# A change to a kernel

A Trainium2 kernel in raw Bass. Each change is traced through the code before it is run; then its result is given, and at the end why.

## The inputs

From the reference program:

~~~python
kernel_name = 'mk_decoder_preln_d1_seqx_r8_9a05ab'
~~~

The reference program's inputs, by name, type and shape:

~~~text
x: float32 [4, 256, 256]
ctx_512: float32 [4, 256, 64]
L0_attn_Wq: float32 [256, 1024]
L0_attn_Wk: float32 [256, 2048]
L0_attn_Wv: float32 [256, 2048]
L0_attn_Wb: float32 [256, 16]
L0_attn_Wa: float32 [256, 8]
L0_attn_A_log: float32 [8]
L0_attn_dt_bias: float32 [8]
L0_attn_conv_q_w: float32 [1024, 1, 4]
L0_attn_conv_k_w: float32 [2048, 1, 4]
L0_attn_conv_v_w: float32 [2048, 1, 4]
L0_attn_Wg: float32 [256, 1024]
L0_attn_norm_w: float32 [128]
L0_attn_Wo: float32 [1024, 256]
L0_xattn_Wq: float32 [64, 64]
L0_xattn_Wk: float32 [64, 64]
L0_xattn_gamma_raw: float32 []
L0_ffn_gate_w: float32 [8, 256]
L0_ffn_base_gate_up: float32 [256, 1408]
L0_ffn_base_down: float32 [704, 256]
L0_ffn_expert_gate_up: float32 [8, 256, 1408]
L0_ffn_expert_down: float32 [8, 704, 256]
~~~

## The kernel

This version passes the check below. Parts that the changes do not touch are left out, as marked.

~~~python
from contextlib import ExitStack
import numpy as np
import concourse.bass as bass
from concourse import mybir
F32 = mybir.dt.float32
ALU = mybir.AluOpType
ACT = mybir.ActivationFunctionType
P = 128
BATCH, SEQ, HID = 4, 256, 256
T = BATCH * SEQ
KT_H = HID // P
TT_N = T // P
HEADS, DH = 8, 128
STEPS = 64
CH = SEQ // STEPS
MU = 2 * STEPS
BC = BATCH * CH
NB = 32
BLOCKS = MU // NB
HALF = NB // 2
CONV = 4
EPS = 1e-5
CTX = 64
TOPK = int(SEQ * 0.3)
ROUNDS = -(-TOPK // 8)
LN_EXP = "natural_log_exp_and_others"
K_PROJ = 10
EXPERTS = 8
JOBS = 2 * T // P + EXPERTS - 1
SLOT_TILES = JOBS + JOBS % 2
# ... lines 31 to 52 left out
MASKS = mask_table()
MASK_AT = {}
# ... lines 55 to 58 left out
MASK_W = _at
def some(v):
    return not isinstance(v, int) or v > 0
class Head:
    def __init__(self, h, par, use):
        self.h, self.par, self.use = h, par, use
def run_heads(step):
    head = lambda h: Head(h, h % 2, h // 2) if 0 <= h < HEADS else None
    for s in range(HEADS + 3):
        step(head(s), head(s - 1), head(s - 2), head(s - 3))
def b_items():
    out = [("gram", b) for b in range(BATCH)]
    for b in range(BATCH):
        out += [("qk", b), ("vtok", b)]
    for kind in LEVEL_KINDS:
        if kind == "t64":
            out += [("kend", b) for b in range(BATCH)]
        out += [(kind, u) for u in range(2)]
    return out
LEVEL_KINDS = ("p32", "t32", "x32", "p64", "t64")
ITEMS = b_items()
B_ITEMS = len(ITEMS)
AT = {item: i for i, item in enumerate(ITEMS)}
QK_END = AT["qk", BATCH - 1] + 1
V_END = AT["vtok", BATCH - 1] + 1
PRE = 3 * BATCH
PER_HEAD = {k: sum(1 for kind, _ in ITEMS if kind == k) for k in dict(ITEMS)}
LEVEL_SLOT = {8: ("p32",), 9: ("t32",), 10: ("x32",), 11: ("p64",)}
def attention(nc, ctx, t, dram):
    sb, sem = t["sb"], t["sem"]
    masks = sb("masks", [P, MASK_W])
    def mask(name, rows=P):
        at, n = MASK_AT[name]
        return masks[0:rows, at:at + n]
    ident, ones = mask("ident"), mask("ones")
    eps, one = (mask("scal")[:, i:i + 1] for i in (3, 4))
# ... lines 95 to 137 left out
    TT = [sb(f"TT{i}", [P, BATCH, CH, MU]) for i in range(2)]
    X1 = sb("X1", [P, BC, STEPS])
    P32 = sb("P32", [P, BC, NB])
    XP = sb("XP", [P, BC, STEPS])
    blk = sb("blk", [P, NB, NB])
    inv = sb("inv", [P, HALF, NB])
    term = sb("term", [P, 136])
    a_blocks = nc.dram_tensor("a_blocks", (BC * BLOCKS * NB * NB,), F32, kind="Internal").ap()
    inverses = nc.dram_tensor("inverses", (BC * BLOCKS * NB * NB,), F32, kind="Internal").ap()
    R = sb("R", [P, BATCH, DH])
    U = R
    S = sb("S", [P, BATCH, DH])
# ... lines 150 to 153 left out
    zt = vraw[0:STEPS, 512:512 + 768].rearrange("p (i n) -> p i n", i=3)
    flat = [w[:, :, :, :].rearrange("p b c n -> p (b c n)") for w in (aT, TT[0], TT[1])]
    hT, kcT = flat[0][0:CTX, 0:T], flat[0][0:CTX, T:2 * T]
    qcT, ctok = flat[1][0:CTX, 0:T], flat[1][:, T:T + 512]
# ... lines 158 to 180 left out
    ctx_used = sem("ctx_used")
    sim_out = sem("sim_out")
    sim_in0 = sem("sim_in0")
    sim_in1 = sem("sim_in1")
# ... lines 185 to 201 left out
    silu_done = sem("silu_done")
# ... lines 203 to 214 left out
    qe_done = sem("qe_done")
# ... lines 216 to 224 left out
    tt_done = sem("tt_done")
    tt_zero = sem("tt_zero")
    zeros_done = sem("zeros_done")
    a_out = sem("a_out")
# ... lines 229 to 235 left out
    r_done = sem("r_done")
    u_mm = sem("u_mm")
    u_done = sem("u_done")
    o_mm = sem("o_mm")
    o_done = sem("o_done")
    s_mm = sem("s_mm")
    s_done = sem("s_done")
    osq_done = sem("osq_done")
    oss_mm = sem("oss_mm")
    kt_copied = sem("kt_copied")
    og_step = sem("og_step")
    wo_mm = sem("wo_mm")
    acc_done = sem("acc_done")
    t["acc_done"] = acc_done
    sim_in = [sim_in0, sim_in1]
    w_in = [w_in0, w_in1]
    wo_in = [wo_in0, wo_in1]
    raised = {"pe": [o_mm, oss_mm, u_mm, wo_mm], "dve": [acc_done, og_step], "act": [osq_done]}
    def raise_once(eng, who):
        for n in raised[who]:
            eng.sem_inc(n, 1)
    left = {"gram": at_done, "qk": qk_used, "kend": kend_done, "vtok": vtok_done, "p32": p32_done, "t32": t32_done, "x32": x32_done, "p64": p64_done, "t64": tt_done}
    def a_free(pe, kind, i, h):
        if kind == "decay":
            if i < 2:
                if some(h):
                    pe.wait_ge(sums_done, 6 * h - 1 + i)
            else:
                pe.wait_ge(dexp_done, 4 * h + i - 1)
        elif kind == "proj":
            if i < 2:
                pe.wait_ge(dexp_done, 4 * h + 3 + i)
            elif i < 7:
                pe.wait_ge(conv_step, 30 * h + 3 * i - 3)
            else:
                pe.wait_ge(conv_step, 30 * h + 3 * i)
        elif kind == "norm":
            if i == 0:
                pe.wait_ge(conv_step, 30 * h + 18)
            elif i < 4:
                pe.wait_ge(sums_done, 6 * h + i)
            elif some(h):
                pe.wait_ge(gate_done, 2 * h - 5 + i)
            elif i == 4:
                pe.wait_ge(conv_step, 30 * h + 30)
            else:
                pe.wait_ge(sums_done, 6 * h + 4)
        elif isinstance(h, int) and h == HEADS - 1:
            pe.wait_ge(sums_done, 6 * HEADS - 1 + i)
        elif i == 0:
            pe.wait_ge(conv_step, 30 * (h + 1) + 30)
        else:
            pe.wait_ge(sums_done, 6 * (h + 1) + 4)
    proj_bank = lambda p: p % 2 if p < 6 else 0
    norm_bank = lambda i: 1 if i < 4 else i % 2
    def b_free(pe, idx, h):
        if idx >= 4:
            kind, k = ITEMS[idx - 4]
            pe.wait_ge(left[kind], PER_HEAD[kind] * h + k + 1)
        elif not isinstance(h, int) or h > 0:
            kind, k = ITEMS[idx - 4 + B_ITEMS]
            pe.wait_ge(left[kind], PER_HEAD[kind] * (h - 1) + k + 1)
    def sync_program(sp):
        sp.dma_start(ctok.rearrange("p (n d) -> p n d", d=CTX),
                     dram["ctx"].rearrange("b s d -> (b s) d").rearrange("(n p) d -> p n d", p=P)).then_inc(ctx_in, 16)
        sp.dma_start(wqk[:, 0:CTX], dram["Wcq"]).then_inc(ctx_in, 16)
        sp.dma_start(wqk[:, CTX:2 * CTX], dram["Wck"]).then_inc(ctx_in, 16)
        sp.dma_start(masks[:, :], dram["masks"]).then_inc(masks_in, 16)
        sp.dma_start(acc[:, :, :], dram["x"].rearrange("b s d -> (b s) d").rearrange("(n p) d -> p n d", p=P)).then_inc(x_in, 16)
        sp.dma_start(wab[:, :, 0:16], dram["Wb"].rearrange("(k p) n -> p k n", p=P)).then_inc(small_in, 16)
        sp.dma_start(wab[:, :, 16:24], dram["Wa"].rearrange("(k p) n -> p k n", p=P)).then_inc(small_in, 16)
        sp.dma_start(rows[:, 0, :], dram["A_log"].rearrange("(a n) -> a n", a=1).to_broadcast([STEPS, HEADS])).then_inc(small_in, 16)
        sp.dma_start(rows[:, 1, :], dram["dt_bias"].rearrange("(a n) -> a n", a=1).to_broadcast([STEPS, HEADS])).then_inc(small_in, 16)
        for i, (w, j) in enumerate((("cq", 0), ("ck", 0), ("ck", 1), ("cv", 0), ("cv", 1))):
            src = dram[w].rearrange("(j h p) a k -> j p h (a k)", p=P, h=HEADS)[j]
            sp.dma_start(cw[:, :, i, :], src).then_inc(small_in, 16)
        sp.dma_start(normw[:, :], dram["norm_w"].rearrange("(p a) -> p a", a=1)).then_inc(small_in, 16)
        for i in range(4):
            if some(8 + i):
                sp.wait_ge(ctx_used, 8 + i)
            sp.dma_start(dram["sim"][2 * i:2 * i + 2].rearrange("n p m -> p n m"),
                         simout[:, i * 512:(i + 1) * 512].rearrange("p (n m) -> p n m", n=2)).then_inc(sim_out, 16)
        sp.wait_ge(sim_out, 64)
        diag = a_blocks.rearrange("(n q r i) -> q r n i", n=BC, q=BLOCKS, r=NB)
        blocks = a_blocks.rearrange("(p x) -> p x", x=NB * NB)
        solved = inverses.rearrange("(p r k i) -> k p r i", k=2, r=HALF, i=NB)
        back = inverses.rearrange("(n q r i) -> q r n i", n=BC, q=BLOCKS, r=NB)
        def gather(B):
            sp.wait_ge(at_done, 4 * B.h + 4)
            for q in range(BLOCKS):
                rows_ = slice(q * NB, (q + 1) * NB)
                sp.dma_start(diag[q], aT[rows_, :, :, rows_].rearrange("p b c n -> p (b c) n")).then_inc(a_out, 16)
            sp.wait_ge(a_out, 16 * BLOCKS * (B.h + 1))
            for k in range(2):
                sp.dma_start(blk[k * STEPS:(k + 1) * STEPS, :, :].rearrange("p r i -> p (r i)"), blocks).then_inc(blk_in, 16)
        def scatter(B):
            sp.wait_ge(inv_done, B.h + 1)
            for k in range(2):
                sp.dma_start(solved[k], inv[k * STEPS:(k + 1) * STEPS, :, :]).then_inc(inv_out, 16)
            sp.wait_ge(inv_out, 32 * (B.h + 1))
            if B.h < 2:
                sp.wait_ge(tt_zero, B.h + 1)
            else:
                sp.wait_ge(u_mm, 4 * (B.h - 1) + 1)
            for q in range(BLOCKS):
                rows_ = slice(q * NB, (q + 1) * NB)
                sp.dma_start(TT[B.par][rows_, :, :, rows_].rearrange("p b c n -> p (b c) n"), back[q]).then_inc(tt_in, 16)
        def step(A, B, C, E):
            if B:
                gather(B)
            if A:
                if A.h >= 2:
                    sp.wait_ge(topk_step, 2 * ROUNDS * (A.h - 1))
                sp.dma_start(simw[A.par][:, :], dram["sim"][A.h]).then_inc(sim_in[A.par], 16)
                if A.h >= 2:
                    sp.wait_ge(proj_done, K_PROJ * (A.h - 1))
                for i, (w, j) in enumerate((("Wq", 0), ("Wk", 0), ("Wk", 1), ("Wv", 0), ("Wv", 1))):
                    src = dram[w].rearrange("(k p) (j h n) -> p k j h n", p=P, n=DH, h=HEADS)[:, :, j, A.h, :]
                    sp.dma_start(wbuf[A.par][:, :, i, :], src).then_inc(w_in[A.par], 16)
            if B:
                scatter(B)
                if B.h >= 2:
                    sp.wait_ge(wo_mm, 4 * (B.h - 1) + 1)
                sp.dma_start(wg[B.par][:, :, :], dram["Wg"].rearrange("(k p) (h n) -> h p k n", p=P, n=DH)[B.h]).then_inc(wo_in[B.par], 16)
                sp.dma_start(wo[B.par][:, :], dram["Wo"].rearrange("(h p) n -> h p n", p=P)[B.h]).then_inc(wo_in[B.par], 16)
            if B and B.h == 0:
                sp.wait_ge(zero_done, 1)
                for m in range(SLOT_TILES):
                    sp.dma_start(dram["slots_x"][m], zero).then_inc(slots_zeroed, 16)
        run_heads(step)
    PROJ = [1, 2, 0, 3, 4]
    def context_products(pe):
        mm = nc.tensor.matmul
        pe.wait_ge(ctx_in, 48)
        for i in range(11):
            bank = bankC[i % 2]
            if some(i - 1):
                pe.wait_ge(ctx_used, i - 1)
            if i < 2:
                for k in range(4):
                    last = nc.tensor.transpose(bank[0:CTX, k * P:(k + 1) * P], ctok[:, (4 * i + k) * CTX:(4 * i + k + 1) * CTX], ident)
            elif i == 2:
                for k in range(2):
                    last = nc.tensor.transpose(bank[0:CTX, k * CTX:(k + 1) * CTX], wqk[:, k * CTX:(k + 1) * CTX], ident[0:CTX, 0:CTX])
            elif i < 7:
                pe.wait_ge(ctx_used, 3)
                w, half = (i - 3) // 2, (i - 3) % 2
                last = mm(bank[0:CTX, :], wqkT[:, w * CTX:(w + 1) * CTX], hT[:, half * 512:(half + 1) * 512], start=True, stop=True)
            else:
                pe.wait_ge(ctx_used, 7)
                for k in range(2):
                    n = 2 * (i - 7) + k
                    last = mm(bank[:, k * SEQ:(k + 1) * SEQ], qcT[:, n * P:(n + 1) * P],
                              kcT[:, n // 2 * SEQ:(n // 2 + 1) * SEQ], start=True, stop=True)
            last.then_inc(ctx_mm, 1)
    def context_copies(act):
        dst = [hT[:, 0:512], hT[:, 512:T], wqkT, qcT[:, 0:512], qcT[:, 512:T], kcT[:, 0:512], kcT[:, 512:T]] \
            + [simout[:, i * 512:(i + 1) * 512] for i in range(4)]
        for i, d in enumerate(dst):
            act.wait_ge(ctx_mm, i + 1)
            rows_, cols = d.shape[0], d.shape[1]
            nc.scalar.activation(d, bankC[i % 2][0:rows_, 0:cols], ACT.Copy).then_inc(ctx_used, 1)
    def tensor_program(pe):
        mm = nc.tensor.matmul
        raise_once(pe, "pe")
        pe.wait_ge(masks_in, 16)
        context_products(pe)
        for n in range(4):
            pe.wait_ge(xn_done, 2 * n + 2)
            for k in range(4):
                tile, kt = 2 * n + k // 2, k % 2
                last = nc.tensor.transpose(bankB[n][:, k * P:(k + 1) * P], xn[:, tile, kt * P:(kt + 1) * P], ident)
            last.then_inc(xnt_mm, 1)
        pe.wait_ge(small_in, 16 * 10)
        pe.wait_ge(xnt_done, 4)
        for bc in range(BC):
            for kt in range(KT_H):
                last = mm(bankA[0][0:STEPS, bc * 24:(bc + 1) * 24], xnT[:, kt, bc * STEPS:(bc + 1) * STEPS], wab[:, kt, :],
                          start=kt == 0, stop=kt == 1)
        last.then_inc(z_mm, 1)
        pe.wait_ge(g_done, 1)
        pe.wait_ge(beta_done, 1)
        gf = g_sb[:, :, :].rearrange("p h n -> p (h n)")
        for i, m in enumerate(("cum", "rest", "ones")):
            mm(bankA[1][:, i * P:(i + 1) * P], mask(m, STEPS), gf, start=True, stop=True)
        for i, m in enumerate(("even", "odd")):
            last = mm(bankA[1][:, 3 * P:4 * P], mask(m, STEPS), beta_sb[:, i, :, :].rearrange("p h n -> p (h n)"),
                      start=i == 0, stop=i == 1)
        last.then_inc(scal_mm, 1)
        pe.wait_ge(scal_done, 4)
        def proj(A, p):
            wblk = PROJ[p // 2]
            if p == 0:
                pe.wait_ge(w_in[A.par], 5 * 16 * (A.use + 1))
            a_free(pe, "proj", p, A.h)
            for kt in range(KT_H):
                last = mm(bankA[proj_bank(p)][:, :], wbuf[A.par][:, kt, wblk, :], xnT[:, kt, (p % 2) * 512:(p % 2 + 1) * 512],
                          start=kt == 0, stop=kt == 1)
            last.then_inc(proj_done, 1)
        def gates(B):
            pe.wait_ge(wo_in[B.par], 32 * (B.use + 1))
            for i in range(2):
                a_free(pe, "gate", i, B.h)
                for kt in range(KT_H):
                    last = mm(bankA[i][:, :], wg[B.par][:, kt, :], xnT[:, kt, i * 512:(i + 1) * 512], start=kt == 0, stop=kt == 1)
                last.then_inc(gate_mm, 1)
        def decays(A, these):
            pe.wait_ge(gm_done, A.h + 1)
            for i in these:
                a_free(pe, "decay", i, A.h)
                mm(bankA[i % 2][:, :], mask("rest" if i < 2 else "ones", STEPS),
                   gm[:, (i % 2) * 8:(i % 2 + 1) * 8, :].rearrange("p n t -> p (n t)"),
                   start=True, stop=True).then_inc(dmat_done, 1)
        def norm(A, i):
            pe.wait_ge(sq_done, 6 * A.h + i + 1)
            a_free(pe, "norm", i, A.h)
            for c in range(4):
                last = mm(bankA[norm_bank(i)][:, c:c + 1], sq[i % 2][:, c * P:(c + 1) * P], ones[:, 0:1], start=True, stop=True)
            last.then_inc(norm_mm, 1)
        def b_item(idx, B):
# ... lines 456 to 458 left out
            if kind in ("gram", "qk", "vtok", "kend"):
# ... lines 460 to 464 left out
                for c in range(CH):
                    out = bank[:, c * P:(c + 1) * P]
                    kc = kraw[:, (b * CH + c) * MU:(b * CH + c + 1) * MU]
                    if kind == "gram":
                        last = mm(out, kc, kc, start=True, stop=True)
                    elif kind == "qk":
                        at = (b * CH + c) * STEPS
                        last = mm(bank[:, c * STEPS:(c + 1) * STEPS], kc, qraw[:, at:at + STEPS], start=True, stop=True)
                    elif kind == "kend":
                        last = nc.tensor.transpose(out, kT[par][:, b, c, :], ident)
                    else:
# ... lines 476 to 479 left out
            if kind == "p32":
                pe.wait_ge(at_done, 4 * h + 2 * n + 2)
                pe.wait_ge(x1_done, 2 * h + 2)
            elif kind == "t32":
                pe.wait_ge(p32_done, 2 * h + n + 1)
            elif kind == "x32":
                pe.wait_ge(t32_done, 2 * h + n + 1)
            elif kind == "p64":
                pe.wait_ge(x32_done, 2 * h + n + 1)
            else:
                pe.wait_ge(p64_done, 2 * h + n + 1)
            for k in range(BC // 2):
                m = n * (BC // 2) + k
                a_m, t_m = aT[:, m // CH, m % CH, :], TT[par][:, m // CH, m % CH, :]
                cols = slice(k * STEPS, (k + 1) * STEPS)
                if kind == "p32":
                    last = mm(bank[:, cols], a_m, X1[:, m, :], start=True, stop=True)
                elif kind == "t32":
                    last = mm(bank[0:32, cols], P32[:, m, :], t_m.rearrange("p (g s c) -> p g s c", s=2, c=32)[:, :, 1, :], start=True, stop=True)
                elif kind == "x32":
                    last = nc.tensor.transpose(bank[0:64, cols], t_m[0:64, 0:64], ident[0:64, 0:64])
                elif kind == "p64":
                    last = mm(bank[64:128, cols], a_m[0:64, 64:128], XP[0:64, m, :], start=True, stop=True)
                else:
                    last = mm(bank[0:64, cols], XP[64:128, m, :], t_m[64:128, 64:128], start=True, stop=True)
            last.then_inc(b_mm, 1)
        def scan(C, slot):
# ... lines 507 to 514 left out
            if ph == 1:
                if c > 0:
                    if some(4 * h + c):
                        pe.wait_ge(o_done, 4 * h + c)
                elif not isinstance(h, int) or h > 0:
                    if some(4 * h):
                        pe.wait_ge(acc_done, 4 * h + 1)
                if c == 0:
                    pe.wait_ge(tt_done, 2 * h + 2)
                for b in range(BATCH):
                    if c > 0:
                        pe.wait_ge(r_done, 12 * h + 4 * (c - 1) + b + 1)
                    last = mm(bankC[1][:, b * P:(b + 1) * P], TT[par][:, b, c, :], R[:, b, :] if c else vtok[par][:, b, c, :],
                              start=True, stop=True)
                last.then_inc(u_mm, 1)
            if ph == 2:
                pe.wait_ge(u_done, 4 * h + c + 1)
# ... lines 532 to 543 left out
        def out_sums(C):
            pe.wait_ge(o_done, 4 * C.h + 4)
            pe.wait_ge(osq_done, C.h + 2)
            for n in range(TT_N):
                last = mm(bankC[0][:, n:n + 1], osq[:, n * P:(n + 1) * P], ones[:, 0:1], start=True, stop=True)
            last.then_inc(oss_mm, 1)
        def out_proj(C):
            pe.wait_ge(og_step, C.h + 2)
            pe.wait_ge(osums_done, C.h + 1)
            for n in range(4):
                if n >= 2:
                    if some(4 * C.h + n - 1):
                        pe.wait_ge(acc_done, 4 * C.h + n)
                for k in range(2):
                    tile = 2 * n + k
                    last = mm(bankC[n % 2][:, k * HID:(k + 1) * HID], og[:, tile * P:(tile + 1) * P], wo[C.par][:, :],
                              start=True, stop=True)
                last.then_inc(wo_mm, 1)
        def step(A, B, C, E):
            if B:
                for idx in range(PRE):
                    b_item(idx, B)
            if E:
                out_sums(E)
            if A:
                decays(A, (0, 1))
            if E:
                out_proj(E)
            for slot in range(12):
                if B:
                    for kind in LEVEL_SLOT.get(slot, ()):
                        for u in range(PER_HEAD[kind]):
                            b_item(AT[kind, u], B)
                if A and slot == 0:
                    decays(A, (2, 3))
                if C:
                    scan(C, slot)
                if A and slot < 10:
                    proj(A, slot)
                if B and slot == 10:
                    gates(B)
                if A and slot >= 6:
                    norm(A, slot - 6)
            if B:
                for idx in range(AT["kend", 0], B_ITEMS):
                    b_item(idx, B)
        run_heads(step)
    def scalar_program(act):
# ... lines 592 to 618 left out
        def evac(A, p):
            act.wait_ge(proj_done, K_PROJ * A.h + p + 1)
            if some(10 * A.h + p - 1):
                act.wait_ge(silu_done, 10 * A.h + p - 1)
            if p == 0:
                act.wait_ge(cwh_done, A.h + 1)
            cb = PROJ[p // 2]
            a(y[p % 2][:, :, :].rearrange("p b t -> p (b t)"), bankA[proj_bank(p)][:, :], ACT.Copy,
              scale=cwh[A.par][:, cb, 3:4]).then_inc(evac_done, 1)
# ... lines 628 to 645 left out
        def gates(B):
            if isinstance(B.h, int) and B.h == 0:
                act.wait_ge(slots_zeroed, 16 * SLOT_TILES)
            for i in range(2):
                if some(2 * B.h + 1 + i):
                    act.wait_ge(gate_mm, 2 * B.h + 1 + i)
                if not isinstance(B.h, int) or B.h >= 2:
                    act.wait_ge(og_step, B.h)
                a(gate[B.par][:, i * 512:(i + 1) * 512], bankA[i][:, :], ACT.Silu).then_inc(gate_done, 1)
        def decays(A, these):
            nc.scalar.preload_act_table_set(LN_EXP)
            for i in these:
                act.wait_ge(dmat_done, 4 * A.h + i + 1)
                if i == 0:
                    if some(4 * A.h):
                        act.wait_ge(at_done, 4 * A.h)
                if i == 2:
                    if some(2 * A.h):
                        act.wait_ge(qe_done, 2 * A.h)
                dst = (dx if i < 2 else ex)[:, (i % 2) * 8:(i % 2 + 1) * 8, :]
                a(dst.rearrange("p n t -> p (n t)"), bankA[i % 2][:, :], ACT.Exp).then_inc(dexp_done, 1)
        def square(A, i):
            if i >= 2:
                act.wait_ge(norm_mm, 6 * A.h + i - 1)
            if i == 0 and (not isinstance(A.h, int) or A.h >= 2):
                act.wait_ge(oss_mm, A.h - 1)
            act.wait_ge(silu_done, 10 * A.h + (4 if i < 4 else 6))
            src = kraw[:, i * 512:(i + 1) * 512] if i < 4 else qraw[:, (i - 4) * 512:(i - 3) * 512]
            a(sq[i % 2], src, ACT.Square).then_inc(sq_done, 1)
        def out_square(C, head):
            act.wait_ge(o_done, 4 * C.h + 4)
            act.wait_ge(oss_mm, C.h + 1)
            act.wait_ge(norm_mm, 6 * head + 6)
            a(osq[:, :], oT[:, :, :].rearrange("p b t -> p (b t)"), ACT.Square).then_inc(osq_done, 1)
        def keep_k(B):
            for b in range(BATCH):
                if b == 0:
                    act.wait_ge(silu_done, 10 * B.h + 10)
                if b == 0 and (not isinstance(B.h, int) or B.h >= 2):
                    act.wait_ge(ks_mm, 3 * (B.h - 1))
                    act.wait_ge(b_mm, B_ITEMS * (B.h - 1))
                a(kT[B.par][:, b, :, :].rearrange("p c n -> p (c n)"), kraw[:, b * 512:(b + 1) * 512], ACT.Copy).then_inc(kt_copied, 1)
        def copy_b(idx, B):
# ... lines 689 to 693 left out
            if kind == "vtok":
                b = n
                if b == 0:
                    act.wait_ge(kn_done, B.h + 1)
                    if B.h >= 2:
                        act.wait_ge(u_mm, 4 * (B.h - 1) + 1)
                for c in range(CH):
                    last = a(vtok[B.par][:, b, c, :], bank[:, c * P:(c + 1) * P], ACT.Copy, scale=kn[:, b * CH + c:b * CH + c + 1])
# ... lines 702 to 704 left out
            full = bank[:, :].rearrange("p (m c) -> p m c", c=STEPS)
            tt = TT[B.par][:, :, :, :].rearrange("p b c n -> p (b c) n")
            if kind == "p32":
                if B.h == 0:
                    act.wait_ge(zeros_done, 1)
                a(P32[32:64, ms, :], full[32:64, :, 0:32], ACT.Copy)
                a(P32[96:128, ms, :], full[96:128, :, 32:64], ACT.Copy).then_inc(p32_done, 1)
            elif kind == "t32":
                a(tt[0:32, ms, 32:64], full[0:32, :, 0:32], ACT.Copy)
                a(tt[64:96, ms, 96:128], full[0:32, :, 32:64], ACT.Copy).then_inc(t32_done, 1)
            elif kind == "x32":
                a(XP[0:64, ms, :], full[0:64, :, :], ACT.Copy).then_inc(x32_done, 1)
            elif kind == "p64":
                a(XP[64:128, ms, :], full[64:128, :, :], ACT.Copy).then_inc(p64_done, 1)
            else:
                a(tt[0:64, ms, 64:128], full[0:64, :, :], ACT.Copy).then_inc(tt_done, 1)
        def scan(C, slot):
            c, ph = slot // 3, slot % 3
            if ph == 2:
                act.wait_ge(o_mm, 4 * C.h + c + 2)
                if c == 0:
                    act.wait_ge(og_step, C.h + 1)
                    act.wait_ge(osq_done, C.h + 1)
                a(oT[:, :, c * STEPS:(c + 1) * STEPS], bankC[1][:, 0:BATCH * STEPS].rearrange("p (b t) -> p b t", b=BATCH),
                  ACT.Copy).then_inc(o_done, 1)
        def step(A, B, C, E):
            if B:
                for idx in range(PRE):
                    copy_b(idx, B)
            if A:
                decays(A, (0, 1))
            if B:
                keep_k(B)
            for slot in range(12):
                if B:
                    for kind in LEVEL_SLOT.get(slot, ()):
                        for u in range(PER_HEAD[kind]):
                            copy_b(AT[kind, u], B)
                if A and slot == 0:
                    decays(A, (2, 3))
                if C:
                    scan(C, slot)
                if A and slot < 10:
                    evac(A, slot)
                if A and 1 <= slot <= 10:
                    silu(A, slot - 1)
                if B and slot == 10:
                    gates(B)
                if A and 5 <= slot <= 10:
                    square(A, slot - 5)
            if B:
                for u in range(2):
                    copy_b(AT["t64", u], B)
            if C:
                out_square(C, A.h if A else HEADS - 1)
        run_heads(step)
    def vector_program(dve):
# ... lines 762 to 809 left out
        def topk(A, k):
            w = simw[A.par][:, :]
            if k == 2 * ROUNDS - 1:
                at = (TOPK - 1) % 8
                ins = v.tensor_copy(thr[:, A.h:A.h + 1], m8[:, at:at + 1])
            elif k % 2 == 0:
                ins = v.max(out=m8[:, :], in_=w)
            else:
                ins = v.match_replace(out=w, in_to_replace=m8[:, :], in_values=w, imm_value=-3.0e38)
            ins.then_inc(topk_step, 1)
        def norm_sum(A, i):
            dve.wait_ge(norm_mm, 6 * A.h + i + 1)
            bank = bankA[norm_bank(i)][:, 0:4]
            if i < 4:
                if i == 0 and some(A.h):
                    dve.wait_ge(kn_done, A.h)
                v.tensor_scalar(ksum[:, 4 * i:4 * i + 4], bank, 1e-24, None, ALU.max).then_inc(sums_done, 1)
            else:
                v.tensor_scalar(qn[:, :, (i - 4) * 4:(i - 3) * 4][:, A.h, :], bank, 1e-24, DH * EPS, ALU.max, ALU.mult).then_inc(sums_done, 1)
        def fold_beta(A):
            if some(A.h):
                dve.wait_ge(dm_done, 2 * A.h)
                dve.wait_ge(sh_done, A.h)
            dve.wait_ge(sums_done, 6 * A.h + 4)
            v.reciprocal(beta_n[:, :], ksum[:, :]).then_inc(beta_step, 1)
            dve.wait_ge(beta_step, 3 * A.h + 1)
            v.scalar_tensor_tensor(out=minus_beta[:, :], in0=beta_n[:, :], scalar=-1.0, in1=scal[:, :, 3, :][:, A.h, :], op0=ALU.mult,
                                   op1=ALU.mult).then_inc(beta_step, 1)
            dve.wait_ge(beta_step, 3 * A.h + 2)
            v.tensor_tensor(beta_n[:, :], beta_n[:, :], scal[:, :, 3, :][:, A.h, :], ALU.mult).then_inc(beta_step, 1)
        def evac_b(idx, B):
# ... lines 841 to 846 left out
            if kind == "gram":
                if b == 0:
                    dve.wait_ge(dm_done, 2 * B.h + 2)
                v.tensor_tensor(aT[:, b, :, :].rearrange("p c (t j) -> p (c t) j", j=2), bank.rearrange("p (t j) -> p t j", j=2),
                                dx[:, b * CH:(b + 1) * CH, :].rearrange("p c (n a) -> p (c n) a", a=1).to_broadcast([P, CH * STEPS, 2]),
                                ALU.mult).then_inc(at_done, 1)
            elif kind == "qk":
                if b == 0 and (not isinstance(B.h, int) or B.h >= 2):
                    if some(4 * (B.h - 1)):
# ... lines 856 to 864 left out
        def turn_blocks(B):
            dve.wait_ge(tt_in, 16 * BLOCKS * (B.h + 1))
            if B.h == 0:
                dve.wait_ge(zeros_done, 1)
            else:
                dve.wait_ge(b_mm, B_ITEMS * (B.h - 1) + AT["p32", 1] + 1)
            tt = TT[B.par][:, :, :, :].rearrange("p b c n -> p (b c) n")
            for g in range(2):
                rows_ = slice(2 * g * NB, (2 * g + 1) * NB)
                v.transpose(X1[rows_, :, g * NB:(g + 1) * NB], tt[rows_, :, rows_]).then_inc(x1_done, 1)
        def scan(C, slot):
            c, ph = slot // 3, slot % 3
# ... lines 877 to 884 left out
            if ph == 1:
                dve.wait_ge(u_mm, 4 * h + c + 2)
                if c == 0:
                    if some(4 * h):
# ... lines 889 to 900 left out
        def out_gate(C):
            dve.wait_ge(osq_done, C.h + 2)
            v.scalar_tensor_tensor(out=og[:, :], in0=oT[:, :, :].rearrange("p b t -> p (b t)"), scalar=normw[:, 0:1],
                                   in1=gate[C.par][:, :], op0=ALU.mult, op1=ALU.mult).then_inc(og_step, 1)
        def out_rms(E):
            dve.wait_ge(oss_mm, E.h + 2)
            v.scalar_tensor_tensor(out=factor[:, :], in0=bankC[0][:, 0:TT_N], scalar=1.0 / DH, in1=qn[:, E.h, :],
                                   op0=ALU.mult, op1=ALU.add).then_inc(osums_done, 1)
        def out_add(E):
            dve.wait_ge(factor_done, E.h + 1)
            for n in range(4):
                dve.wait_ge(wo_mm, 4 * E.h + n + 2)
                for k in range(2):
                    tile = 2 * n + k
                    last = v.scalar_tensor_tensor(out=acc[:, tile, :], in0=bankC[n % 2][:, k * HID:(k + 1) * HID],
                                                  scalar=factor[:, tile:tile + 1], in1=acc[:, tile, :], op0=ALU.mult, op1=ALU.add)
                last.then_inc(acc_done, 1)
        def step(A, B, C, E):
            if B:
                for idx in range(PRE):
                    evac_b(idx, B)
            if E:
                out_rms(E)
                out_add(E)
            for slot in range(12):
                if B:
                    if slot == 7:
                        turn_blocks(B)
                if C:
                    scan(C, slot)
                if A and slot < 10:
                    conv(A, slot)
                if A and slot >= 6:
                    norm_sum(A, slot - 6)
                if A and slot == 9:
                    fold_beta(A)
            if B:
                for b in range(BATCH):
                    evac_b(AT["kend", b], B)
            if C:
                out_gate(C)
        run_heads(step)
    def gpsimd_program(pool):
        g = nc.gpsimd
        g.memset(zero, 0.0).then_inc(zero_done, 1)
        g.memset(X1[:, :, :], 0.0)
        g.memset(P32[:, :, :], 0.0).then_inc(zeros_done, 1)
        pool.wait_ge(masks_in, 16)
        pool.wait_ge(small_in, 160)
        pool.wait_ge(scal_done, 4)
        g.tensor_scalar(scal[:, :, 0, :], scal[:, :, 0, :], -1.0, None, ALU.mult).then_inc(scal_done, 1)
        pool.wait_ge(scal_done, 5)
        def start(A):
            h = A.h
            if not isinstance(h, int) or h >= 2:
                if some(30 * (h - 1)):
                    pool.wait_ge(conv_step, 30 * (h - 1))
            g.tensor_copy(cwh[A.par][:, :, :].rearrange("p a k -> p (a k)"),
                          cw[:, :, :, :].rearrange("p h a k -> p h (a k)")[:, h, :]).then_inc(cwh_done, 1)
            if some(4 * h):
                pool.wait_ge(dmat_done, 4 * h)
            g.tensor_tensor(gm[:, :, :], g_sb[:, h, :].rearrange("p (n a) -> p n a", a=1).to_broadcast([STEPS, BC, STEPS]),
                            mask("upto", STEPS).rearrange("p (a n) -> p a n", a=1).to_broadcast([STEPS, BC, STEPS]),
                            ALU.mult).then_inc(gm_done, 1)
        def norm(A):
            pool.wait_ge(sums_done, 6 * A.h + 4)
            if some(4 * A.h):
                pool.wait_ge(vtok_done, 4 * A.h)
            g.tensor_tensor(kn[:, :], ksum[:, :], half.to_broadcast([P, BC]), ALU.pow).then_inc(kn_done, 1)
        def out_rms(E):
            pool.wait_ge(osums_done, E.h + 1)
            g.tensor_tensor(factor[:, :], factor[:, :], minus_half.to_broadcast([P, TT_N]), ALU.pow).then_inc(factor_done, 1)
        def decays(A):
            h = A.h
            pool.wait_ge(dexp_done, 4 * h + 2)
            if some(4 * h):
                pool.wait_ge(qk_used, 4 * h)
            g.tensor_tensor(dm[:, :, :], dx[:, :, :], mask("seen").rearrange("p (a n) -> p a n", a=1).to_broadcast([P, BC, STEPS]),
                            ALU.mult).then_inc(dm_done, 1)
        def fold_beta(A):
            h = A.h
            pool.wait_ge(dm_done, 2 * h + 1)
            pool.wait_ge(beta_step, 3 * h + 3)
            g.tensor_tensor(dx[:, :, :], dx[:, :, :], minus_beta[:, :].rearrange("p (n a) -> p n a", a=1).to_broadcast([P, BC, STEPS]),
                            ALU.mult).then_inc(dm_done, 1)
        def scalars(A):
            h = A.h
            if not isinstance(h, int) or h >= 2:
                pool.wait_ge(r_done, 12 * (h - 1))
                pool.wait_ge(u_done, 4 * (h - 1))
                pool.wait_ge(s_done, 12 * (h - 1))
            g.tensor_copy(sh[A.par][:, 0:3, :].rearrange("p a k -> p (a k)"),
                          scal[:, :, 0:3, :].rearrange("p h a k -> p h (a k)")[:, h, :])
            g.tensor_copy(sh[A.par][:, 3, :], beta_n[:, :]).then_inc(sh_done, 1)
        def q_decay(A):
            for i in range(2):
                pool.wait_ge(silu_done, 10 * A.h + 5 + i)
                if i == 0:
                    pool.wait_ge(dexp_done, 4 * A.h + 4)
                    if not isinstance(A.h, int) or A.h >= 2:
                        if some(4 * (A.h - 1)):
                            pool.wait_ge(o_mm, 4 * (A.h - 1) + 1)
                g.tensor_tensor(qE[A.par][:, 2 * i:2 * i + 2, :, :].rearrange("p b c t -> p (b c t)"), qraw[:, i * 512:(i + 1) * 512],
                                ex[:, i * 8:(i + 1) * 8, :].rearrange("p n t -> p (n t)"), ALU.mult).then_inc(qe_done, 1)
        def clear(B):
            if B.h == 0:
                pool.wait_ge(ctx_used, 11)
            else:
                pool.wait_ge(sim_out, 64)
            g.memset(TT[B.par][:, :, :, :].rearrange("p b c n -> p (b c n)"), 0.0).then_inc(tt_zero, 1)
        def invert(B):
            n = 3 + 2 * (NB - 1) - 1
            if B.h:
                pool.wait_ge(inv_out, 32 * B.h)
            g.memset(inv[:, :, :], 0.0).then_inc(inv_step, 1)
            pool.wait_ge(inv_step, n * B.h + 1)
            for k in range(2):
                half_ = inv[k * STEPS:(k + 1) * STEPS, :, :]
                g.affine_select(out=half_, in_=half_, pattern=[[-2, HALF], [1, NB]], compare_op=ALU.not_equal, fill=1.0, base=-k,
                                channel_multiplier=0).then_inc(inv_step, 1)
            pool.wait_ge(blk_in, 32 * (B.h + 1))
            for j in range(NB - 1):
                r, k = j // 2 + 1, NB - 1 - j
                step_term = term[:, 0:r * k].rearrange("p (r i) -> p r i", i=k)
                pool.wait_ge(inv_step, n * B.h + 2 * j + 3)
                g.tensor_tensor(step_term, inv[:, 0:r, j:j + 1].to_broadcast([P, r, k]), blk[:, j:j + 1, j + 1:].to_broadcast([P, r, k]),
                                ALU.mult).then_inc(inv_step, 1)
                pool.wait_ge(inv_step, n * B.h + 2 * j + 4)
                g.tensor_tensor(inv[:, 0:r, j + 1:], inv[:, 0:r, j + 1:], step_term, ALU.add).then_inc(inv_done if j == NB - 2 else inv_step, 1)
        def step(A, B, C, E):
            if B and B.h < 2:
                clear(B)
            if A:
                start(A)
            if E:
                out_rms(E)
            if B:
                invert(B)
            if A:
                decays(A)
                norm(A)
                fold_beta(A)
                scalars(A)
                q_decay(A)
        run_heads(step)
    return {"sync": sync_program, "pe": tensor_program, "act": scalar_program, "dve": vector_program, "pool": gpsimd_program}
FF = 704
FFH = FF // 2
FT = -(-FF // P)
FT_ROWS = [min(P, FF - k * P) for k in range(FT)]
WAYS = EXPERTS + 1
BACK_EARLY = 8
BASE_FIRST = 6
def feed_forward(nc, t, dram):
    sb, sem, acc, thr = t["sb"], t["sem"], t["acc"], t["thr"]
    gu = t["banks"][0:4]
    tr = t["banks"][4:6]
    dn = t["banks"][6:8]
    masks = sb("f_masks", [P, MASK_W])
    at, _ = MASK_AT["ident"]
    ident = masks[:, at:at + P]
    at, _ = MASK_AT["scal"]
    eps = masks[:, at + 3:at + 4]
    iota = masks[:, at + 8:at + 16]
    ones_m, later = (masks[:, MASK_AT[n][0]:MASK_AT[n][0] + P] for n in ("ones", "strict"))
    tile_no, filled = (masks[:, MASK_AT[n][0]:MASK_AT[n][0] + MASK_AT[n][1]] for n in ("tiles", "filled"))
    stats = sb("f_stats", [P, TT_N, 6])
    mv = sb("f_mv", [P, 2, TT_N, 2])
    lnv = sb("f_lnv", [P, TT_N])
    rstd = sb("f_rstd", [P, 2, TT_N])
    gam = sb("f_gam", [P, 4])
    small = sb("f_small", [P, 4, TT_N])
    gwT = sb("f_gwT", [P, KT_H, EXPERTS])
    gw = sb("f_gw", [EXPERTS, HID])
    lg = sb("f_lg", [P, TT_N, EXPERTS])
    top = sb("f_top", [P, TT_N, 8])
    idx = sb("f_idx", [P, TT_N, 8], mybir.dt.uint32)
    idxf = sb("f_idxf", [P, TT_N, 8])
    hot = sb("f_hot", [P, 2, TT_N, EXPERTS])
    picked = sb("f_picked", [P, 4, TT_N, EXPERTS])
    start = sb("f_start", [P, 4, EXPERTS])
    grid = sb("f_grid", [P, SLOT_TILES, EXPERTS])
    slotf = sb("f_slotf", [P, 2, TT_N])
    slot = sb("f_slot", [P, 2, TT_N], mybir.dt.uint32)
    expf = sb("f_expf", [P, SLOT_TILES])
    expi = sb("f_expi", [P, SLOT_TILES], mybir.dt.int32)
    xg = [sb(f"f_xg{i}", [P, HID]) for i in range(2)]
    xgT = [sb(f"f_xgT{i}", [P, KT_H, P]) for i in range(2)]
    yb = [sb(f"f_yb{i}", [P, HID]) for i in range(2)]
    back = [sb(f"f_back{i}", [P, HID]) for i in range(4)]
    x2T = sb("f_x2T", [P, KT_H, T])
    sg = sb("f_sg", [P, 2, FFH])
    av = sb("f_act", [P, 2, FF])
    aT = sb("f_actT", [P, 2, FT, P])
    wgu = sb("f_wgu", [P, WAYS, KT_H, 2 * FF])
    wdn = sb("f_wdn", [P, WAYS, FT, HID])
    last_w = wgu[:, WAYS - 1, :, :].rearrange("p k n -> p (k n)")
    prev_w = wgu[:, WAYS - 2, :, :].rearrange("p k n -> p (k n)")
    third_w = wgu[:, WAYS - 3, :, :].rearrange("p k n -> p (k n)")
    simb = last_w[:, 0:2048].rearrange("p (n m) -> p n m", n=TT_N)
    am = prev_w[:, 0:2048].rearrange("p (n m) -> p n m", n=TT_N)
    xn2 = third_w[:, 0:2048].rearrange("p (n m) -> p n m", n=TT_N)
    f_in = sem("f_in")
    f_sim_in = sem("f_sim_in")
    f_gw_in = sem("f_gw_in")
    f_sig = sem("f_sig")
    f_gam = sem("f_gam")
    f_am = sem("f_am")
    f_tr_mm = sem("f_tr_mm")
    f_ls = sem("f_ls")
    f_mv = sem("f_mv")
    f_rstd = sem("f_rstd")
    f_x2 = sem("f_x2")
    f_ln2 = sem("f_ln2")
    f_xn2 = sem("f_xn2")
    f_x2t_mm = sem("f_x2t_mm")
    f_x2t = sem("f_x2t")
    f_gwt_mm = sem("f_gwt_mm")
    f_gwt = sem("f_gwt")
    f_lg_mm = sem("f_lg_mm")
    f_route = sem("f_route")
    f_picked = sem("f_picked")
    f_stats = sem("f_stats")
    f_term = sem("f_term")
    f_rank_mm = sem("f_rank_mm")
    f_slots = sem("f_slots")
# ... lines 1127 to 1146 left out
    def free(eng):
        eng.wait_ge(t["acc_done"], 4 * HEADS + 1)
# ... lines 1149 to 1154 left out
        def fetch(m, par, use):
            if not isinstance(m, int) or m >= 2:
                sp.wait_ge(f_at_mm, 2 * (m + BASE_FIRST) - 6)
            sp.dma_start(xg[par][:, :], dram["slots_x"][m]).then_inc(xg_in[par], 16)
# ... lines 1159 to 1179 left out
        def store(m, par):
            sp.wait_ge(f_y, m + 1)
            sp.dma_start(dram["slots_y"][m], yb[par][:, :]).then_inc(y_out[par], 16)
        for par in range(2):
# ... lines 1184 to 1198 left out
    def tensor_program(pe):
# ... lines 1200 to 1232 left out
        def ranks():
            pe.wait_ge(f_picked, 1)
            m = picked[:, 0, :, :].rearrange("p n e -> p (n e)")
            mm(dn[1][:, 64:128], later, m, start=True, stop=True)
            mm(dn[1][:, 128:192], ones_m, m, start=True, stop=True).then_inc(f_rank_mm, 1)
        def gate_up(job, xt, e, part):
            for c in (2 * part, 2 * part + 1):
                at = (c % 2) * FF + (c // 2) * FFH
                if some(job):
                    pe.wait_ge(f_act, 2 * job - 1 + c // 2)
                for k in range(KT_H):
                    last = mm(gu[c][:, 0:FFH], xt[:, k, :], wgu[:, e, k, at:at + FFH], start=k == 0, stop=k == 1)
                last.then_inc(f_gu_mm, 1)
        def base(job, n):
            pe.wait_ge(f_w_landed, 1)
            return lambda part: gate_up(job, x2T[:, :, n * P:(n + 1) * P], 0, part)
        def routed(m, par):
            e = pe.value_load(expi[0:1, m:m + 1] if isinstance(m, int) else expi[0:1, bass.ds(m, 1)], min_val=0, max_val=EXPERTS - 1)
            pe.wait_ge(f_w_landed, e + 2)
            pe.wait_ge(f_xgt, 2 * m + 2)
            return (lambda part: gate_up(m + BASE_FIRST, xgT[par], e + 1, part)), e + 1
        def turn_job(job, par, e, products, turn=None):
# ... lines 1255 to 1273 left out
            if isinstance(job, int) and job == 0:
                pe.wait_ge(f_gwt, 1)
            elif isinstance(job, int) and job == 1:
                pe.wait_ge(f_slots, 1)
            else:
# ... lines 1279 to 1314 left out
        def inv_std(i):
            if some(TT_N * (i + 1)):
                act.wait_ge(f_mv, TT_N * (i + 1))
            a(lnv[:, :], mv[:, i, :, 1], ACT.Ln, bias=eps).then_inc(f_rstd, 1)
            act.wait_ge(f_rstd, 2 * i + 1)
            a(rstd[:, i, :], lnv[:, :], ACT.Exp, scale=-0.5).then_inc(f_rstd, 1)
# ... lines 1321 to 1329 left out
        def silu(job, half):
            act.wait_ge(f_gu_mm, 4 * job + 2 * half + 1)
            if some(job):
                act.wait_ge(f_act, 2 * job - 1 + half)
            a(sg[:, half, :], gu[2 * half][:, 0:FFH], ACT.Silu).then_inc(f_silu, 1)
        def copy_t(job, par, turn=None):
            if not isinstance(job, int) or job >= 2:
                act.wait_ge(f_dn_mm, job - 1)
            for half in range(2):
                act.wait_ge(f_at_mm, 2 * job + half + 1)
                if turn is not None:
                    a(xgT[turn][:, half, :], tr[half][:, 3 * P:4 * P], ACT.Copy).then_inc(f_xgt, 1)
                if half == 0:
                    a(aT[:, par, 0:3, :].rearrange("p k c -> p (k c)"), tr[0][:, 0:3 * P], ACT.Copy).then_inc(f_at, 1)
                else:
                    a(aT[:, par, 3:5, :].rearrange("p k c -> p (k c)"), tr[1][:, 0:2 * P], ACT.Copy)
                    a(aT[0:FT_ROWS[-1], par, 5, :], tr[1][0:FT_ROWS[-1], 2 * P:3 * P], ACT.Copy).then_inc(f_at, 1)
        def turn_job(job, par, turn=None):
            silu(job + 1, 0)
            copy_t(job, par, turn)
            silu(job + 1, 1)
# ... lines 1351 to 1365 left out
        def link(ins):
            count[0] += 1
            ins.then_inc(chain, 1)
            dve.wait_ge(chain, count[0])
        def moments(i):
            for n in range(TT_N):
                if i:
                    dve.wait_ge(f_x2, 2 * n + 2)
                v.bn_stats(stats[:, n, :], acc[:, n, :]).then_inc(f_stats, 1)
            for n in range(TT_N):
                dve.wait_ge(f_stats, TT_N * i + n + 1)
                v.bn_aggr(mv[:, i, n, :], stats[:, n, :]).then_inc(f_mv, 1)
# ... lines 1378 to 1423 left out
        def weigh():
            dve.wait_ge(f_exp, 1)
            link(v.tensor_scalar(small[:, 2, :], small[:, 1, :], 1.0, None, ALU.add))
            link(v.reciprocal(small[:, 2, :], small[:, 2, :]))
            link(v.tensor_tensor(small[:, 3, :], small[:, 1, :], small[:, 2, :], ALU.mult))
# ... lines 1429 to 1456 left out
        def gated(job, par):
            for half in range(2):
                dve.wait_ge(f_silu, 2 * job + half + 1)
                dve.wait_ge(f_gu_mm, 4 * job + 2 * half + 2)
                if half == 0 and not (isinstance(job, int) and job < 2):
                    dve.wait_ge(f_at_mm, 2 * job - 2)
                v.tensor_tensor(av[:, par, half * FFH:(half + 1) * FFH], sg[:, half, :], gu[2 * half + 1][:, 0:FFH],
                                ALU.mult).then_inc(f_act, 1)
        def add_base(job, n):
            dve.wait_ge(f_dn_mm, job + 1)
            v.tensor_tensor(acc[:, n, :], dn[job % 2][:, 0:HID], acc[:, n, :], ALU.add).then_inc(f_add, 1)
        def keep_routed(m, par, use):
            dve.wait_ge(f_dn_mm, m + BASE_FIRST + 1)
            dve.wait_ge(y_out[par], 16 * use + 1)
            v.tensor_copy(yb[par][:, :], dn[par][:, 0:HID]).then_inc(f_y, 1)
            dve.wait_ge(f_y, m + 1)
            dve.sem_inc(f_add, 1)
        def add_back(k):
            n, j = k // 2, k % 2
            dve.wait_ge(back_in[k % 4], 16 * (k // 4 + 1))
            if some(k):
                dve.wait_ge(f_back, k)
            v.scalar_tensor_tensor(out=acc[:, n, :], in0=back[k % 4][:, :], scalar=small[:, 2 + j, n:n + 1], in1=acc[:, n, :],
                                   op0=ALU.mult, op1=ALU.add).then_inc(f_back, 1)
# ... lines 1481 to 1526 left out
def build(nc, dram):
    with ExitStack() as ctx:
        t = {}
        t["sem"] = lambda name: ctx.enter_context(nc.semaphore(name))
        t["banks"] = [ctx.enter_context(nc.psum_tensor(f"bank{i}", [P, 512], F32)) for i in range(8)]
        keep = lambda name, shape, dt=F32: ctx.enter_context(nc.sbuf_tensor(name, shape, dt))
        t["acc"] = keep("acc", [P, TT_N, HID])
        t["thr"] = keep("thr", [P, TT_N])
        with ExitStack() as first:
            t["sb"] = lambda name, shape, dt=F32: first.enter_context(nc.sbuf_tensor(name, shape, dt))
            one = attention(nc, first, t, dram)
        t["sb"] = keep
        two = feed_forward(nc, t, dram)
        block = ctx.enter_context(nc.Block())
        @block.sync
        def _(sp):
            one["sync"](sp)
            two["sync"](sp)
        @block.tensor
        def _(pe):
            one["pe"](pe)
            two["pe"](pe)
        @block.scalar
        def _(act):
            one["act"](act)
            two["act"](act)
        @block.vector
        def _(dve):
            one["dve"](dve)
            two["dve"](dve)
        @block.gpsimd
        def _(pool):
            one["pool"](pool)
            two["pool"](pool)
NAMES = {"x": "x", "ctx": "ctx_512", "Wcq": "L0_xattn_Wq", "Wck": "L0_xattn_Wk", "gamma": "L0_xattn_gamma_raw",
# ... lines 1562 to 1566 left out
def kernel(**inputs):
# ... lines 1568 to 1573 left out
    for short, name in NAMES.items():
# ... lines 1575 to 1578 left out
        dram[short] = nc.dram_tensor(f"in_{short}", a.shape, _mybir.dt.from_np(a.dtype), kind="ExternalInput").ap()
    table = _np.concatenate([MASKS[k] for k in MASKS], axis=1)
    arrays["in_masks"] = table
    dram["masks"] = nc.dram_tensor("in_masks", table.shape, F32, kind="ExternalInput").ap()
    dram["sim"] = nc.dram_tensor("similarities", (TT_N, P, SEQ), F32, kind="Internal").ap()
    dram["slots_x"] = nc.dram_tensor("slots_x", (SLOT_TILES, P, HID), F32, kind="Internal").ap()
    dram["slots_y"] = nc.dram_tensor("slots_y", (JOBS, P, HID), F32, kind="Internal").ap()
    dram["out"] = nc.dram_tensor("out_0", (BATCH, SEQ, HID), F32, kind="ExternalOutput").ap()
# ... lines 1587 to 1590 left out
~~~

## The check

Each version is built for the chip and then run in the instruction-level simulator with its race detector on. The run must end, and the outputs must be finite and agree with the reference within bounds. A version can fail by a data race, a semaphore race, a deadlock, NaN or inf, wrong values, a read of memory that it has not written, or a refusal by the build. The simulator fills memory that was never written with NaN and refuses most reads of bytes that still belong to an earlier tile.

## Change 1, to the kernel above

~~~diff
--- before.py
+++ after.py
@@ -333,10 +333,7 @@
             for k in range(2):
                 sp.dma_start(solved[k], inv[k * STEPS:(k + 1) * STEPS, :, :]).then_inc(inv_out, 16)
             sp.wait_ge(inv_out, 32 * (B.h + 1))
-            if B.h < 2:
-                sp.wait_ge(tt_zero, B.h + 1)
-            else:
-                sp.wait_ge(u_mm, 4 * (B.h - 1) + 1)
+            sp.wait_ge(tt_zero, B.h + 1)
             for q in range(BLOCKS):
                 rows_ = slice(q * NB, (q + 1) * NB)
                 sp.dma_start(TT[B.par][rows_, :, :, rows_].rearrange("p b c n -> p (b c) n"), back[q]).then_inc(tt_in, 16)
@@ -1005,9 +1002,12 @@
         def clear(B):
             if B.h == 0:
                 pool.wait_ge(ctx_used, 11)
+            elif B.h == 1:
+                pool.wait_ge(sim_out, 64)
             else:
-                pool.wait_ge(sim_out, 64)
-            g.memset(TT[B.par][:, :, :, :].rearrange("p b c n -> p (b c n)"), 0.0).then_inc(tt_zero, 1)
+                pool.wait_ge(u_mm, 4 * (B.h - 1) + 1)
+            stale = TT[B.par][:, :, :, 3 * NB:].rearrange("p b c n -> p (b c) n")
+            g.memset(stale if B.h >= 2 else TT[B.par][:, :, :, :].rearrange("p b c n -> p (b c n)"), 0.0).then_inc(tt_zero, 1)
         def invert(B):
             n = 3 + 2 * (NB - 1) - 1
             if B.h:
@@ -1028,7 +1028,7 @@
                 pool.wait_ge(inv_step, n * B.h + 2 * j + 4)
                 g.tensor_tensor(inv[:, 0:r, j + 1:], inv[:, 0:r, j + 1:], step_term, ALU.add).then_inc(inv_done if j == NB - 2 else inv_step, 1)
         def step(A, B, C, E):
-            if B and B.h < 2:
+            if B:
                 clear(B)
             if A:
                 start(A)
~~~

### Trace

1. Hunks.
   - Hunk 1: in `scatter`, SP's wait before the `TT` diagonal DMAs becomes `tt_zero >= B.h + 1` for every head. Before, `B.h >= 2` waited on `u_mm`.
   - Hunk 2: `clear` gains a third branch waiting on `u_mm >= 4 * (B.h - 1) + 1`. For `B.h >= 2` it memsets `TT[B.par][:, :, :, 96:128]`, and all heads raise `tt_zero`.
   - Hunk 3: the Pool `step` calls `clear(B)` for all eight heads.

2. Counts of `tt_zero`. Pool raises it once per head in head order, so 1, 2, 3 … 8. SP waits for 1 at head 0, 3 at head 2, 8 at head 7. Only one memset per head can meet each value, and Pool is the sole raiser. Heads 0 and 1 keep `ctx_used >= 11` and `sim_out >= 64` and the full memset. Closed by `.then_inc(tt_zero, 1)`.

3. Does `u_mm` cover the last use of the slot? `raise_once` gives `u_mm` a base of 1, and each head adds four (slots 1, 4, 7, 10). At head 2 the wait is 5, so head 0 is finished. At head 5 it is 17, so heads 0 to 3 are finished. At head 7 it is 25, so heads 0 to 5 are finished. Head h-2 holds the same parity, and its printed `scan` reads `TT[par][:, b, c, :]` end with that fourth increment. Parts of `scan` are left out. The increment sits on the last matmul, and the Trainium skill's TensorE page says matmuls complete in program order.

4. Are earlier writers of head h-2 also ordered before the memset? The t64 copies raise `tt_done`, and PE waits `tt_done >= 2 * h + 2` before the first U product. The t32 copies raise `t32_done`, awaited by x32. The diagonal DMAs raise `tt_in`, awaited by DVE, whose transposes raise `x1_done`, awaited by p32. All lead to `u_mm`, so no access is left unordered.

5. Is the memset ordered before the new head's writes? SP waits for `tt_zero` before issuing the four `back[q]` DMAs. DVE waits for `tt_in`, PE for `x1_done`, ACT for `b_mm`. The t32 and t64 copies therefore follow the memset. SP's removed `u_mm` wait still holds indirectly, because Pool waited for it before raising `tt_zero`. The later `wg` and `wo` loads have their own `wo_mm` wait.

6. Which contents does the clear change? Columns 96:128 hold rows 0:64 from t64, rows 64:96 from t32, and rows 96:128 from the diagonal DMA. All three are rewritten for the new head, so nothing needed is lost. Does any product read them before that? The t32 product takes `[:, :, 1, :]`, columns 32:64 and 96:128, over all 128 rows. `P32` is nonzero in rows 32:64 and 96:128. So rows 32:64 of columns 96:128 enter the group-1 result, and the intended block needs zero there.
   The old code left the former head's t64 values in that place. The check's bounds evidently let that through. The new memset gives the exact zero.

7. Is 96:128 enough? For output columns 32:64, rows 96:128 are below the diagonal and were never written after the first memset. Rows 32:64 are the fresh diagonal block. Stale rows 0:32 meet zero `P32` rows. x32 reads `[0:64, 0:64]` after `t32_done`, and t64 reads `[64:128, 64:128]` after t32. Stale columns 64:96 of rows 0:64 are read only by U, after t64 rewrites them. Nothing is missing.

8. Can the early Pool wait deadlock? In step s, B is s-1 and the awaited head is s-3, which is C in step s-1. PE issues its fourth U product at slot 10 of step s-1. That needs p32 to x32 of head s-2, whose `invert` Pool ran in step s-1, and the projections and `start(A)` of step s-1. Pool has issued all of that before step s.
   `start(A)` of head s feeds `gm_done` and `cwh_done`, first awaited in step s. `factor_done` for E of step s-1 was also served earlier. At s=3 Pool waits for 5, head 0, scanned in step 2. At s=8, B is 7 and the wait is 25, head 5, scanned in step 7. No cycle appears.

9. Operand legality. `stale` is `[128, 16, 32]` with steps 128 and 1; b steps 512, which is four c steps, so `(b c)` merges. The start is element 96, fp32 aligned, in SBUF. Pool neighbours touch `gm`, `cwh` and `inv`, not `TT`. No allocation changes.

10. The riskiest access is the Pool memset over a `TT` slot in flight. It is closed by `pool.wait_ge(u_mm, 4 * (B.h - 1) + 1)` on one side and `sp.wait_ge(tt_zero, B.h + 1)` on the other. Values move toward the exact inverse. The forecast is a pass; the left-out lines are the remaining doubt.

Verdict before the run: it passes the check (chance of passing: 91 in 100).

### Result

The version passed the check. It also gave the right result on a Trainium2 chip.

## Why change 1 passed

A near version failed with a data race:

~~~text
RaceCondition: Serialization hazard (Pool instruction with Q7 core 2 writing SBUF partitions 32-47 then Pool instruction with Q7 core 0 writing SBUF partitions 32-47): the earlier instruction is Pool instruction #168 and engine Pool is only synchronized with Pool instructions through #162 when the current instruction issues; two Q7 cores both reading, or both writing, the same 16 SBUF partitions at the same time can corrupt data and hang the Pool engine (seen on trn2 hardware). Make the Pool engine wait for the earlier instruction's completion before it issues the current one.
Earlier instruction:
[cut]
~~~

From that version to this one:

~~~diff
--- before.py
+++ after.py
@@ -1007,5 +1007,5 @@
             else:
                 pool.wait_ge(u_mm, 4 * (B.h - 1) + 1)
-            stale = TT[B.par][NB:2 * NB, :, :, 3 * NB:].rearrange("p b c n -> p (b c) n")
+            stale = TT[B.par][:, :, :, 3 * NB:].rearrange("p b c n -> p (b c) n")
             g.memset(stale if B.h >= 2 else TT[B.par][:, :, :, :].rearrange("p b c n -> p (b c n)"), 0.0).then_inc(tt_zero, 1)
         def invert(B):
~~~

The easiest break is the new memset itself. It is a Pool instruction whose own branch waits only on `u_mm`, so Pool's preceding instructions may still be running. As the message shows, Q7 cores are counted from an operand's start partition, and two cores must not write the same 16 partitions unless Pool waits for the earlier instruction.

`stale = TT[B.par][:, :, :, 3 * NB:]` starts at partition 0, like the `qE` products that `q_decay` issues before the next `clear`. Core 2 therefore keeps partitions 32-47 in both. The Trainium skill's GPSIMD page says each core starts an instruction after finishing its own share of the one before, so no extra wait is needed.

The near version wrote `TT[B.par][NB:2 * NB, ...]`, starting at 32, so core 0 wrote 32-47. Instruction #168, with core 2 on 32-47, was not known complete; Pool was synchronized only through #162. #168 is likely one of the `q_decay` products, as the message is cut.

The other handshakes hold too: `u_mm` covers the old readers, and SP's `tt_zero` wait precedes the new diagonal DMAs. In the kernel before, `clear` ran only for heads 0 and 1, always over all partitions.

The trace in hindsight. The forecast was right. Steps 2 to 5 and 8 decided the cross-engine order, and their values 5, 17 and 25 recount correctly. The column argument of steps 6 and 7 holds too.

Step 9 is incomplete in "Pool neighbours touch `gm`, `cwh` and `inv`". The instructions before `clear` are the `qE` products of `q_decay`, and `factor` can follow. The step never compared start partitions, so the hazard the near version met was not examined.

Step 3 noted left-out parts of `scan`; the pass settles that doubt for the simulator, and the chip gave the right result.

To carry over. When a Pool instruction is added or its partition slice changes, compare its start partition with those of earlier Pool instructions not yet waited for: where slices that both instructions read, or both write, overlap, a different start gives the same 16 partitions to another Q7 core and needs a completion wait or an explicit drain.
